# A change to a kernel

A Trainium2 kernel in raw Bass. Each change is traced through the code before it is run; then its result is given, and at the end why.

## The inputs

From the reference program:

~~~python
kernel_name = 'mk_recurrent_d2_jaxref_r8_55c615'
~~~

The reference program's inputs, by name, type and shape:

~~~text
L0_attn_x: float32 [1, 2048, 128]
L0_attn_w_dw: float32 [128, 3]
L0_attn_w_pw: float32 [128, 128]
L0_attn_w_qkv: float32 [384, 128]
L0_attn_w_o: float32 [128, 128]
L0_attn_w_gate: float32 [128, 128]
L0_attn_b_gate: float32 [128]
L0_attn_ln_g: float32 [128]
L0_attn_ln_b: float32 [128]
L0_attn_w_moe_gate: float32 [4, 128]
L0_attn_w1: float32 [4, 512, 128]
L0_attn_b1: float32 [4, 512]
L0_attn_w2: float32 [4, 128, 512]
L0_attn_b2: float32 [4, 128]
L0_ffn_Wg: float32 [128, 16]
L0_ffn_W1: float32 [16, 128, 256]
L0_ffn_b1: float32 [16, 256]
L0_ffn_W2: float32 [16, 256, 128]
L0_ffn_b2: float32 [16, 128]
L1_attn_qkv: float32 [128, 3, 16, 64]
L1_attn_q_bias: float32 [16, 64]
L1_attn_positional: float32 [32, 16, 64]
L1_attn_out_kernel: float32 [1024, 128]
L1_attn_out_bias: float32 [128]
L1_ffn_W_r: float32 [128, 128]
L1_ffn_W_k: float32 [128, 128]
L1_ffn_W_v: float32 [128, 128]
L1_ffn_mu_r: float32 [128]
L1_ffn_mu_k: float32 [128]
~~~

## The kernel

This version passes the check below. Parts that the changes do not touch are left out, as marked.

~~~python
from contextlib import ExitStack
import numpy as np
import concourse.bass as bass
from concourse import mybir
F32 = mybir.dt.float32
BF16 = mybir.dt.bfloat16
F16 = mybir.dt.float16
ACT = mybir.ActivationFunctionType
ALU = mybir.AluOpType
AX_X = mybir.AxisListType.X
AX_XY = mybir.AxisListType.XY
P = 128
T = 2048
D = 128
NT = T // P
CW = 512
NC = T // CW
TPC = CW // P
HEADS, HS, FREQS = 16, 64, 32
PAIRS = HEADS // 2
VW = 2 * HS + 1
# ... lines 22 to 26 left out
MH, MD = 16, 8
# ... lines 28 to 35 left out
B_TILES = [(c, j) for c in range(NC) for j in range(TPC * (c + 1))]
A_TILES = [(i, cc) for i in range(NT) for cc in range(i // TPC + 1)]
NB = len(B_TILES)
LEAD = 10
def a_end(c):
# ... lines 41 to 52 stand in the diff
    items = {n: [] for n in range(SLOTS)}
    items[4].append(("turn", -1, 3))
    items[7].append(("project", -1, 3))
    for n, a in enumerate(A_SLOTS):
        if last and a[0] == 2:
            continue
        for c in range(NC):
            if a[1] == a_end(c) - 1 and n + 2 < SLOTS:
                items[n + 2].append(("maxima", a[0], c))
    if not last:
        n = LEAD + 5
# ... lines 64 to 69 left out
        assert n <= NB
# ... lines 71 to 90 left out
def ahead(p):
    return isinstance(p, int) and p == -1
def layernorm(dve, step, s_ln, s_sqrt, tok, stats, mv, vare, std, rstd, newt):
# ... lines 94 to 99 left out
    dve.tensor_scalar(vare[:], mv[:, :, 1], EPS, None, ALU.add).then_inc(s_ln, 1)
# ... lines 101 to 107 left out
def mixer0(nc, dram, keep, t0):
    ident = keep["ident"]
    x_tok, xn_tok, xnT, x2T = t0["x_tok"], t0["xn_tok"], t0["xnT"], t0["x2T"]
    with ExitStack() as ctx:
        def sb(name, shape, dt=F32):
            return ctx.enter_context(nc.sbuf_tensor(name, shape, dt))
        def sem(name):
            return ctx.enter_context(nc.semaphore(name))
# ... lines 116 to 122 left out
        ones = sb("ones0", [P, CW])
# ... lines 124 to 133 left out
        last = sb("last0", [P, MD + 1])
        z = sb("z0", [P, 3, CW])
        den, attn = sb("den0", [P, CW]), sb("attn0", [P, CW])
        def banks(name, n):
            return [ctx.enter_context(nc.psum_tensor(f"{name}{i}", [P, CW], F32)) for i in range(n)]
# ... lines 139 to 145 left out
        s_sum, s_relu, s_exp, s_phi = sem("rot_summed"), sem("phi_relu"), sem("phi_exp"), sem("phi_done")
# ... lines 147 to 167 left out
        def _(sp):
            for c in range(NC):
                a = slice(TPC * c, TPC * (c + 1))
                sp.dma_start(x_tok[:, a, :], dram["x"].rearrange("(n p) d -> p n d", p=P)[:, a, :]).then_inc(s_x, 16)
            for dst, src in ((w_dw, "w_dw"), (w_sq, "w_sq"), (cos, "cos0"), (sin, "sin0"), (b_gate, "b_gate"),
                             (w_vrep, "w_vrep"), (sel, "sel0")):
                sp.dma_start(dst[:], dram[src]).then_inc(s_w, 16)
            for name in ("wq", "wk", "wv", "bq"):
                sp.dma_start(keep[name][:], dram[name]).then_inc(s_later, 16)
            sp.dma_start(keep["wo"][:, 1:, :], dram["wo"]).then_inc(s_later, 16)
            for name in LATER:
                sp.dma_start(t0[name][:], dram[name]).then_inc(s_later, 16)
# ... lines 180 to 247 left out
        def _(act):
# ... lines 249 to 253 left out
            def projections(c, m):
                if m in (3, 5):
# ... lines 256 to 259 left out
                    act.activation(neg[:, j, :], neg[:, j, :], ACT.Exp, scale=-1.0).then_inc(s_exp, 1)
# ... lines 261 to 276 left out
            for c in range(NC):
                if c + 1 < NC:
                    first_tap(c + 1)
                for m in range(SC):
                    g = SC * c + m
                    act.wait_ge(s_cum, g + 1)
                    act.activation(last[:, m:m + 1], cum[:, g % 3, CW - 1:CW], ACT.Copy).then_inc(s_last, 1)
# ... lines 284 to 286 left out
        def _(pool):
            def projections(c, m):
# ... lines 289 to 296 left out
                elif m in (2, 4):
# ... lines 298 to 300 left out
                    pool.tensor_tensor(qk[:, j, :], qk[:, j, :], qk2[:, j, :], ALU.add).then_inc(s_sum, 1)
# ... lines 302 to 315 left out
        def _(dve):
# ... lines 317 to 321 left out
            def projections(c, m):
                if m == 0:
                    yc = y[:, c % 2, :]
                    dve.wait_ge(s_tap, 2 * c + 1)
                    dve.scalar_tensor_tensor(yc, xnT[:, span(c, 1)], w_dw[:, 1:2], yc, ALU.mult, ALU.add).then_inc(s_tap, 1)
                    dve.wait_ge(s_tap, 2 * c + 2)
                    dve.scalar_tensor_tensor(yc, xnT[:, span(c, 2)], w_dw[:, 2:3], yc, ALU.mult, ALU.add).then_inc(s_y, 1)
# ... lines 329 to 342 left out
                elif m in (5, 7):
                    j = (m - 5) // 2
                    dve.wait_ge(s_exp, 2 * c + j + 1)
                    if c >= 2:
                        dve.wait_ge(s_z, SC * (c - 1))
                    dve.scalar_tensor_tensor(phi[:, c % 2, j, :], qk[:, j, :], 0.0, neg[:, j, :], ALU.max,
                                             ALU.add).then_inc(s_phi, 1)
            def finish(c, m):
# ... lines 351 to 360 left out
                elif m == 7:
# ... lines 362 to 365 left out
                    dve.tensor_tensor(x2T[:, span(c)], x2T[:, span(c)], x1T[:, span(c, 1)], ALU.add).then_inc(s_x2, 1)
# ... lines 367 to 371 left out
            dve.memset(last[:], 0.0).then_inc(s_last, 1)
# ... lines 373 to 382 left out
            for c in range(NC):
# ... lines 384 to 386 left out
                for m in range(SC):
# ... lines 388 to 402 left out
                    dve.tensor_tensor_scan(cum[:, g % 3, :], ones[:], src, last[:, m:m + 1], ALU.mult,
                                           ALU.add).then_inc(s_cum, 1)
# ... lines 405 to 410 left out
def experts0(nc, dram, keep, t0):
    x_tok, W1, W2, be1, be2 = (t0[n] for n in ("x_tok", "W1", "W2", "be1", "be2"))
    ident = keep["ident"]
    xn_tok, xnT, x2T, s_tok = t0["xn_tok"], t0["xnT"], t0["x2T"], t0["s_tok"]
    slot, y_tok, xe = t0["slot"], t0["y_tok"], t0["xe"]
    with ExitStack() as ctx:
        def sb(name, shape, dt=F32):
            return ctx.enter_context(nc.sbuf_tensor(name, shape, dt))
        def sem(name):
            return ctx.enter_context(nc.semaphore(name))
# ... lines 421 to 463 left out
        wq, wk, wv, wo, wpos, bpos, bq, ones, sigma = (keep[n] for n in ("wq", "wk", "wv", "wo", "wpos", "bpos", "bq", "ones", "sigma"))
# ... lines 465 to 493 left out
        UNITS = [(i, cc) for i in range(NT) for cc in range(NC)]
# ... lines 495 to 499 left out
        def _(sp):
# ... lines 501 to 504 left out
            sp.dma_start(xe[:], dram["xe_rows"].rearrange("(n p) d -> p n d", p=P)).then_inc(s_xe, 16)
            sp.wait_ge(s_rh, RE)
            for dst, src in ((wqT, "wqT"), (pblk, "pblk")):
                sp.dma_start(dst, dram[src]).then_inc(s_turn_w, 16)
# ... lines 509 to 531 left out
        def _(pe):
# ... lines 533 to 576 left out
            def route_rows():
                for _ in range(PER_HB):
# ... lines 579 to 581 left out
                    i, cc = UNITS[u]
# ... lines 583 to 586 left out
                    pe.matmul(R[u % 2][:], ohT[:, i * P:(i + 1) * P], mvT[:, span(cc)], start=True, stop=True).then_inc(s_r, 1)
# ... lines 588 to 655 left out
            def column_sums(squares):
                for k in range(2):
                    pe.matmul(R[k][:], ones[:], squares[:, k * CW:(k + 1) * CW], start=True, stop=True).then_inc(s_hn1, 1)
            def weights1(n):
                if n == ROUTED_AT + 1:
                    pe.wait_ge(s_sq, 1)
                    pe.wait_ge(s_ye, XC)
                    for k in range(2):
                        pe.matmul(R[k][:], ones[:], sq[:, k * CW:(k + 1) * CW], start=True, stop=True).then_inc(s_nsum, 1)
# ... lines 665 to 701 left out
        def _(act):
# ... lines 703 to 746 left out
            for n in range(len(GROUPS)):
# ... lines 748 to 763 left out
                elif n == ROUTED_AT + 4:
                    act.wait_ge(s_wp, 3)
                    act.activation(bpos[:], G[0][:, 0:PAIRS], ACT.Copy).then_inc(s_wpc, 1)
# ... lines 767 to 772 left out
        def _(dve):
# ... lines 774 to 820 left out
            def count_rows():
# ... lines 822 to 824 left out
                i, cc = UNITS[u]
# ... lines 826 to 857 left out
            def add(n):
# ... lines 859 to 869 left out
            for c in range(NC):
                k = ("B2", c)
                dve.wait_ge(s_g, number[k] + 1)
                dve.tensor_tensor(s_tok[:, tiles(c), :], t4(bank(k)[:]), s_tok[:, tiles(c), :], ALU.add).then_inc(s_b2, 1)
                dve.wait_ge(s_b2, c + 1)
                dve.sem_inc(s_gf[number[k] % 2], 1)
            def routed():
                for e in range(RE):
                    dve.wait_ge(s_ry, e + 1)
                    dve.tensor_scalar(yeT[:, e * CAP:(e + 1) * CAP], G[e % 2][:, 0:CAP], be2[:, e:e + 1], None,
                                      ALU.add).then_inc(s_yT, 1)
# ... lines 881 to 884 left out
            def column_tops(first, which):
                for k in range(2):
                    dve.wait_ge(s_hn1, first + k + 1)
                    out = top2[:, which, k * H2:(k + 1) * H2]
                    if which < 2:
                        dve.tensor_reduce(out, R[k][:].rearrange("p (h d) -> p h d", d=HS), AX_X, ALU.max).then_inc(s_hr1, 1)
# ... lines 891 to 906 left out
            def scales():
# ... lines 908 to 928 left out
                for h in range(2):
                    at = slice(HS * h, HS * (h + 1))
                    dve.tensor_tensor(bq[at, :], bq[at, :], by_q[at, :].rearrange("p (j h) -> p j h", h=2)[:, :, h], ALU.mult)
                dve.wait_ge(s_wpc, 3)
                for s in range(4):
                    at = slice(FREQS * s, FREQS * (s + 1))
# ... lines 935 to 961 left out
            for c in range(NC):
# ... lines 963 to 966 left out
                dve.tensor_tensor(x_tok[:, tiles(c), :], x_tok[:, tiles(c), :], g[:, tiles(c), :], ALU.add).then_inc(s_end, 1)
# ... lines 968 to 977 left out
        for name, shape, dt in (
                ("x_tok", [P, NT, D], F32), ("xn_tok", [P, NT, D], F32), ("s_tok", [P, NT, D], F32),
                ("x2T", [P, T], F32), ("xnT", [P, T + 2], F32), ("slot", [P, NT], I32),
                ("wg", [P, RE], F32), ("rank_order", [P, RE], F32), ("below", [P, P], F32),
                ("ln_g", [P, 1], F32), ("ln_b", [P, 1], F32), ("w_mg", [P, ME], F32),
                ("w1", [P, ME * HB, P], F32), ("b1", [P, ME * HB], F32),
# ... lines 984 to 993 left out
def setup1(nc, dram, keep, x1_tok):
    ident, xT = keep["ident"], keep["xT"]
    with ExitStack() as ctx:
        def sb(name, shape, dt=F32):
            return ctx.enter_context(nc.sbuf_tensor(name, shape, dt))
        def sem(name):
            return ctx.enter_context(nc.semaphore(name))
# ... lines 1001 to 1037 left out
        def _(sp):
            sp.dma_start(dram["x1_kept"], x1_tok[:].rearrange("p n d -> p (n d)")).then_inc(s_st, 16)
# ... lines 1040 to 1042 left out
            sp.dma_start(dram["gate_kept"], gate[:].rearrange("p n d -> p (n d)")).then_inc(s_st, 16)
# ... lines 1044 to 1049 left out
        def _(dve):
# ... lines 1051 to 1062 left out
            dve.tensor_scalar(vare[:], mv[:, :, 1], EPS, None, ALU.add).then_inc(s_ln, 1)
# ... lines 1064 to 1073 left out
            for c in range(NC):
# ... lines 1075 to 1077 left out
                dve.scalar_tensor_tensor(xk[:, a:b], diff[:, a:b], mu[:, 1:2], xT[:, a:b], ALU.mult,
                                         ALU.add).then_inc(s_mix, 1)
                dve.scalar_tensor_tensor(xr[:, a:b], diff[:, a:b], mu[:, 0:1], xT[:, a:b], ALU.mult,
                                         ALU.add).then_inc(s_mix, 1)
# ... lines 1082 to 1090 left out
        def _(act):
            act.wait_ge(s_ln, 1)
            act.activation(std[:], vare[:], ACT.Sqrt).then_inc(s_sqrt, 1)
            for c in range(NC):
                act.wait_ge(s_turn, c + 1)
                act.activation(xT[:, 1 + c * CW:1 + (c + 1) * CW], B[c % 2][:], ACT.Copy).then_inc(s_xT, 1)
# ... lines 1097 to 1107 left out
        def _(pe):
# ... lines 1109 to 1127 left out
            for c in range(NC):
                if c >= 2:
                    pe.wait_ge(s_rkv, c - 1)
                for i in range(TPC):
                    t = c * CW + i * P
# ... lines 1133 to 1140 stand in the diff
    QHI, QLO, KHI, KLO = range(4)
    with ExitStack() as ctx:
        def sb(name, shape, dt=F32):
            return ctx.enter_context(nc.sbuf_tensor(name, shape, dt))
        def sem(name):
            return ctx.enter_context(nc.semaphore(name))
# ... lines 1147 to 1151 left out
        stage_pos = sb("stage_pos", [P, T], F16)
        stage_v = sb("stage_v", [P, NT, 2, VW], F16)
        pair_wq = sb("pair_wq", [P, P])
# ... lines 1155 to 1165 stand in the diff
        osb = sb("osb", [P, 2, TPC, VW])
        rsum = sb("rsum", [P, 2, TPC])
        oadd = sb("oadd", [P, TPC, HS])
        otok = sb("otok", [P, NT, P])
        oT = sb("oT", [P, CW])
        S = [ctx.enter_context(nc.psum_tensor(f"S{i}", [P, CW], F32)) for i in range(2)]
        A = [ctx.enter_context(nc.psum_tensor(f"A{i}", [P, CW], F32)) for i in range(2)]
        O = ctx.enter_context(nc.psum_tensor("O", [P, 2, CW], F32))
# ... lines 1174 to 1179 stand in the diff
        s_st = sem("scores")
# ... lines 1181 to 1190 stand in the diff
        s_rec = sem("sums_inverted")
        s_oad = sem("outputs_joined")
        s_otok = sem("outputs_scaled")
# ... lines 1194 to 1205 left out
        for last in (False, True):
            items, k = plan_items(last), 0
            plan[last] = {}
            for n in range(SLOTS):
                plan[last][n] = []
                for (kind, rel, c) in items[n]:
                    plan[last][n].append((kind, rel, c, (base_n + k, (k + base_n) % 2, base_bank[(k + base_n) % 2] + k // 2)))
                    k += 1
            if not last:
# ... lines 1215 to 1222 left out
        PRO_A = NB - LEAD
        PER_A = len(A_SLOTS)
        HIGHS = 4 * NC
# ... lines 1226 to 1231 stand in the diff
            full = prob[:, m % PB, 0:w]
            engine.wait_ge(s_exp, SLOTS * p + m + 1)
            engine.tensor_tensor(plow[:, m % PB, 0:w], full, full.bitcast(BF16).rearrange("p (q e) -> p q e", e=2)[:, :, 1],
                                 ALU.subtract).then_inc(done, 1)
        def column(t, p):
            return t[:, p:p + 1] if isinstance(p, int) else t[:, bass.ds(p, 1)]
        block = ctx.enter_context(nc.Block())
# ... lines 1239 to 1244 stand in the diff
                for k in (QHI, QLO):
                    r = k * 2 * FREQS + FREQS * h
                    sp.dma_start(heads[h][k][HS:RH, a:b], stage_pos[r:r + FREQS, a:b]).then_inc(s_move[c], 16)
# ... lines 1248 to 1253 left out
            def move_max(h, c, tok, p):
                _, b, before = count(tok, p)
                sp.wait_ge(s_free[b], before + 1)
                sp.dma_start(heads[h][QHI][RH:KR, c * CW:(c + 1) * CW], mrow[:, c, :]).then_inc(s_mrow[c], 16)
            def staged(last_tok, before_tok, p):
                for tok in (last_tok, before_tok):
                    _, b, before = count(tok, p)
                    sp.wait_ge(s_free[b], before + 1)
            sp.wait_ge(s_init, 1)
            for c in range(NC):
                last = [x[3] for x in pro_items if x[2] == c][-2:]
# ... lines 1265 to 1270 left out
            sp.dma_start(acc[:], dram["out_bias"]).then_inc(s_const, 16)
            for (_, _, c, tok) in pro_max:
                move_max(0, c, tok, 0)
            def pair(p, last):
                items = plan[last]
                preps = [x[3] for n in range(SLOTS) for x in items[n] if x[0] in ("q", "k", "pos", "v", "possum")]
                for n in range(SLOTS):
# ... lines 1278 to 1280 left out
                    if n == NB - 1 and not last:
                        staged(preps[-1], preps[-2], p)
                        sp.wait_ge(s_st, SLOTS * p + NB)
                        sp.wait_ge(s_pv, SLOTS * p + NB)
                        move_head(0)
                if not last:
# ... lines 1287 to 1293 stand in the diff
            pair(PAIRS - 1, True)
            for c in range(NC):
                sp.wait_ge(s_fin, 2 * c + 2)
# ... lines 1297 to 1300 left out
        def _(pool):
            def weights(p, p_next, first):
                if not first:
                    pool.wait_ge(s_item, base_n + PER * p)
                at = slice(p_next * P, (p_next + 1) * P) if isinstance(p_next, int) else bass.ds(p_next * P, P)
                pool.tensor_copy(pair_wq[:], wq[:, at])
                pool.tensor_copy(pair_wk[:], wk[:, at])
                pool.tensor_copy(pair_b[:, 0:1], column(bq, p_next))
                pool.tensor_copy(pair_b[:, 1:2], column(bpos, p_next))
                pool.tensor_copy(pair_wpos[:], wpos[:, at]).then_inc(s_pair, 1)
            def scale(k, h, c, g):
                pool.wait_ge(s_oev, g + 2)
                pool.wait_ge(s_otok, g + 1)
                at = (slice(None), slice(TPC * c, TPC * (c + 1)), slice(HS * h, HS * (h + 1)))
                pool.tensor_tensor(oadd[:], osb[:, k, :, 0:HS], osb[:, k, :, HS + 1:VW], ALU.add).then_inc(s_oad, 1)
                pool.wait_ge(s_oad, g + 1)
                pool.wait_ge(s_rec, g + 1)
                pool.tensor_tensor(otok[at], oadd[:], rsum[:, k, :].unsqueeze(2).to_broadcast([P, TPC, HS]),
# ... lines 1319 to 1324 stand in the diff
            pool.wait_ge(s_const, 16)
            table = acc[HS:RH, :, :].rearrange("p n d -> p (n d)")
            for h in (0, 1):
# ... lines 1328 to 1335 left out
            pool.sem_inc(s_otok, 1)
            def pair(p, last):
                if not last:
# ... lines 1339 to 1344 stand in the diff
                        h, (c, j) = m // NB, B_TILES[m % NB]
                        if j == TPC * (c + 1) - 1:
                            if h == 0 and c == 0:
# ... lines 1348 to 1354 stand in the diff
            return next(x[3] for n in range(SLOTS) for x in items[n] if x[0] == "pos" and x[2] == c)
        def turn_item(items, rel, c):
            return next(x[3] for n in range(SLOTS) for x in items[n] if x[:3] == ("turn", rel, c))
        @block.tensor
        def _(pe):
            def item(kind, rel, c, tok, p, pos_tok=None, turn_tok=None):
                _, b, before = count(tok, max(p, 0) if isinstance(p, int) else p)
                if not isinstance(before, int) or before > 0:
                    pe.wait_ge(s_free[b], before)
                out = M[b]
                a0, a1 = c * CW, (c + 1) * CW
                if kind in ("q", "k", "pos"):
# ... lines 1367 to 1369 left out
                    ins = pe.matmul(out[:], w[:], xT[:, 1 + a0:1 + a1], start=True, stop=True)
                elif kind == "possum":
                    _, b2, before2 = count(pos_tok, max(p, 0) if isinstance(p, int) else p)
                    pe.wait_ge(s_free[b2], before2 + 1)
                    ins = pe.matmul(out[0:2 * FREQS, :], fold[:], turned[:], start=True, stop=True)
                elif kind == "v":
                    w = wv[:, (p + 1) * P:(p + 2) * P] if isinstance(p, int) else wv[:, bass.ds((p + 1) * P, P)]
                    for i in range(TPC):
# ... lines 1378 to 1388 stand in the diff
                    for i in range(TPC):
                        ins = pe.transpose(out[:, i * P:(i + 1) * P], otok[:, TPC * c + i, :], ident[:])
                elif kind == "project":
                    _, b2, before2 = count(turn_tok, p)
                    pe.wait_ge(s_free[b2], before2 + 1)
                    w = wo[:, p + 1 + rel, :] if isinstance(p, int) else wo[:, bass.ds(p + (1 + rel), 1), :]
                    for i in range(TPC):
                        ins = pe.matmul(out[:, i * P:(i + 1) * P], oT[:, i * P:(i + 1) * P], w, start=True, stop=True)
                ins.then_inc(s_item, 1)
            def row_scores(h, a, g):
                i, cc = A_TILES[a]
# ... lines 1400 to 1420 stand in the diff
            def values(h, c, j, n):
                r = max(0, j - TPC * c)
                high = prob[:, n % PB, :].bitcast(BF16).rearrange("p (q e) -> p q e", e=2)
                for s in range(r, TPC):
                    cs = slice((s - r) * P, (s - r + 1) * P)
                    at = (s % 2) * VW
                    done = j == TPC * c + s
                    pe.matmul(O[:, s // 2, at:at + VW], high[:, cs, 1], vh[h][:, j, :], start=(j == 0 and s % 2 == 0),
                              stop=False, skip_group_check=True)
                    ins = pe.matmul(O[:, s // 2, at:at + HS + 1], plow[:, n % PB, cs], vh[h][:, j, 0:HS + 1], start=False,
                                    stop=done, skip_group_check=True)
# ... lines 1432 to 1436 left out
            for a in range(PRO_A):
                i, cc = A_TILES[a]
                if i % TPC == 0 and cc == 0:
                    pe.wait_ge(s_move[i // TPC], 2 * MOVES)
                if a >= 2:
                    pe.wait_ge(s_max, a - 1)
# ... lines 1443 to 1446 left out
            def pair(p, last):
                items = plan[last]
                def score_tile(n):
                    h, (c, j) = n // NB, B_TILES[n % NB]
                    if n >= 2:
                        pe.wait_ge(s_exp, SLOTS * p + n - 1)
# ... lines 1453 to 1455 left out
                def row_tile(n):
                    rel, a = A_SLOTS[n]
                    if not (last and rel == 2):
                        i, cc = A_TILES[a]
                        if i % TPC == 0 and cc == 0 and rel > 0:
                            pe.wait_ge(s_move[i // TPC], 2 * MOVES * (p + 1) + (MOVES if rel == 2 else 0))
                        pe.wait_ge(s_max, PRO_A + PER_A * p + n - 1)
                        row_scores(rel % 2, a, PRO_A + n)
                def value_tile(m):
# ... lines 1465 to 1470 left out
                    pe.wait_ge(s_low_pool if pool else s_low, split_before(SLOTS - 1, pool) * p + split_before(m, pool))
                    values(h, c, j, m)
                for n in range(0, SLOTS + DRAIN, 2):
                    two = (n, n + 1)
                    for k in two:
                        if k < SLOTS:
                            score_tile(k)
                    for k in two:
                        if k < SLOTS:
                            row_tile(k)
                            for (kind, rel, c, tok) in items[k]:
                                item(kind, rel, c, tok, p, pos_tok=pos_item(items, c) if kind == "possum" else None,
                                     turn_tok=turn_item(items, rel, c) if kind == "project" else None)
# ... lines 1484 to 1490 stand in the diff
                item(kind, rel, c, (tok[0] - PER * (PAIRS - 1), tok[1], tok[2] - PER // 2 * (PAIRS - 1)), PAIRS - 1,
                     turn_tok=(fin_items[0][3][0], fin_items[0][3][1], fin_items[0][3][2] - PER // 2 * (PAIRS - 1)))
        @block.scalar
        def _(act):
            def item(kind, rel, c, tok, p, highs):
                it = max(p, 0) if isinstance(p, int) else p
# ... lines 1497 to 1501 left out
                if kind in ("q", "k"):
                    if not ahead(p) and kind == "q":
# ... lines 1504 to 1508 left out
                elif kind == "possum":
                    act.activation(stage_pos[0:2 * FREQS, a0:a1], M[b][0:2 * FREQS, :], ACT.Copy).then_inc(s_high, 1)
# ... lines 1511 to 1527 left out
            def pair(p, last):
                for n in range(SLOTS + DRAIN):
                    if n < SLOTS:
                        h, (c, j) = n // NB, B_TILES[n % NB]
                        w = CW - max(0, j - TPC * c) * P
                        if n % NB == 0:
                            act.activation(pair_s[:, h:h + 1], column(sigma, 2 * p + h), ACT.Copy).then_inc(s_sig, 1)
                            act.wait_ge(s_sig, 2 * p + h + 1)
                        act.wait_ge(s_st, SLOTS * p + n + 1)
                        if n >= PB:
                            act.wait_ge(s_pv, SLOTS * p + n - PB + 1)
                        act.activation(prob[:, n % PB, 0:w], S[n % 2][:, 0:w], ACT.Exp,
                                       scale=pair_s[:, h:h + 1]).then_inc(s_exp, 1)
                        for (kind, rel, c, tok) in plan[last][n]:
                            item(kind, rel, c, tok, p, 0)
                    if n >= DRAIN:
                        m = n - DRAIN
                        h, (c, j) = m // NB, B_TILES[m % NB]
                        if j == TPC * (c + 1) - 1:
                            g = NC * h + c
                            act.wait_ge(s_pv, SLOTS * p + m + 1)
                            if g > 0:
# ... lines 1550 to 1556 stand in the diff
            act.wait_ge(s_item, tok[0] + 1)
            act.activation(oT[:], M[tok[1]][:], ACT.Copy).then_inc(s_free[tok[1]], 1)
        @block.vector
        def _(dve):
            def item(kind, rel, c, tok, p, high):
                it = max(p, 0) if isinstance(p, int) else p
# ... lines 1563 to 1567 left out
                if kind == "pos":
                    ins = dve.scalar_tensor_tensor(turned[:], M[b][:], pair_b[:, 1:2], angle[:, a0:a1], ALU.add, ALU.mult)
                elif kind == "project":
                    s = acc[:, TPC * c:TPC * (c + 1), :]
                    ins = dve.tensor_tensor(s, M[b][:].rearrange("p (n d) -> p n d", d=D), s, ALU.add)
                else:
                    dve.wait_ge(s_high, HIGHS * (p + 1) + high + 1)
                    if kind == "q":
                        ins = dve.scalar_tensor_tensor(stage[QLO][:, a0:a1], M[b][:], pair_b[:, 0:1], stage[QHI][:, a0:a1],
                                                       ALU.add, ALU.subtract)
                    elif kind == "k":
                        ins = dve.tensor_tensor(stage[KLO][:, a0:a1], M[b][:], stage[KHI][:, a0:a1], ALU.subtract)
                    elif kind == "possum":
                        ins = dve.tensor_tensor(stage_pos[2 * FREQS:4 * FREQS, a0:a1], M[b][0:2 * FREQS, :],
                                                stage_pos[0:2 * FREQS, a0:a1], ALU.subtract)
                    elif kind == "v":
                        t = slice(TPC * c, TPC * (c + 1))
                        ins = dve.tensor_tensor(stage_v[:, t, :, HS + 1:VW], M[b][:].rearrange("p (n h d) -> p n h d", n=TPC, h=2),
                                                stage_v[:, t, :, 0:HS], ALU.subtract)
                ins.then_inc(s_free[b], 1)
            def row_max(h, a, g, p, head):
# ... lines 1589 to 1608 stand in the diff
            def pair(p, last):
                high = 0
                for n in range(SLOTS + DRAIN + 1):
                    if 1 <= n <= SLOTS and not on_pool(n - 1):
                        split(dve, n - 1, p, s_low)
                    if n < SLOTS:
                        rel, a = A_SLOTS[n]
                        if not (last and rel == 2):
                            row_max(rel % 2, a, PRO_A + n, p, 2 * p + rel)
                        for (kind, rel, c, tok) in plan[last][n]:
                            item(kind, rel, c, tok, p, high)
                            high += kind in ("q", "k", "possum", "v")
                    if n >= DRAIN + 1:
                        m = n - DRAIN - 1
                        h, (c, j) = m // NB, B_TILES[m % NB]
# ... lines 1624 to 1630 stand in the diff
            for c in range(NC):
                s = acc[:, TPC * c:TPC * (c + 1), :].rearrange("p n d -> p (n d)")
                if c == NC - 1:
                    tok = fin_items[1][3]
                    dve.wait_ge(s_item, tok[0] + 1)
                    dve.tensor_tensor(s, M[tok[1]][:], s, ALU.add).then_inc(s_free[tok[1]], 1)
                else:
                    tok = next(x[3] for n in range(SLOTS) for x in plan[True][n] if x[:3] == ("project", 0, c))
                    tok = (tok[0], tok[1], count(tok, PAIRS - 1)[2])
                dve.wait_ge(s_free[tok[1]], tok[2] + 1)
                dve.tensor_tensor(s, s, xT[:, c * CW:(c + 1) * CW], ALU.mult).then_inc(s_fin, 1)
                dve.wait_ge(s_fin, 2 * c + 1)
                dve.tensor_tensor(s, s, angle[:, c * CW:(c + 1) * CW], ALU.add).then_inc(s_fin, 1)
def load_constants(nc, dram, keep):
    with ExitStack() as ctx:
        s_tables = ctx.enter_context(nc.semaphore("tables_loaded"))
        s_ones = ctx.enter_context(nc.semaphore("ones_set"))
# ... lines 1648 to 1654 stand in the diff
            sp.wait_ge(s_ones, 1)
# ... lines 1656 to 1663 stand in the diff
SCRATCH = [("x1_kept", [P, T]), ("gate_kept", [P, T]), ("xe_rows", [SLOT_ROWS, D]), ("ye_rows", [SLOT_ROWS, D])]
def build(nc, dram, out):
    for name, shape in SCRATCH:
        dram[name] = nc.dram_tensor(name, shape, F32, kind="Internal").ap()
    with ExitStack() as ctx:
        keep = {}
        for name, shape, dt in KEEP_BOTH + KEEP_L1:
            keep[name] = ctx.enter_context(nc.sbuf_tensor("keep_" + name, shape, dt))
        load_constants(nc, dram, keep)
        before_attention1(nc, dram, keep)
        attention1(nc, dram, keep, out)
def tables():
    f = np.float32
    i = np.arange(P)
    out = {}
    inv = (f(1.0) / np.power(f(10000.0), np.arange(0, MD, 2, dtype=f) / f(MD))).astype(f)
    theta = (np.arange(T, dtype=f)[:, None] * inv[None]).astype(np.float64)
    r = i % MD
    out["cos0"] = np.cos(theta)[:, r // 2].T.astype(f)
    out["sin0"] = (np.sin(theta)[:, r // 2] * np.where(r % 2 == 0, -1, 1)[None]).T.astype(f)
    same = (i // MD)[:, None] == (i // MD)[None]
    out["sel0"] = np.stack([same & (r[None] == m) for m in range(MD)] + [same], 1).astype(f)
    out["rank_order"] = np.broadcast_to(RE - np.arange(RE, dtype=f), (P, RE))
    out["below"] = (i[None] < i[:, None]).astype(f)
    w = 1250.0 ** (-(np.arange(0, FREQS, 2)) / FREQS)
    angle = w[:, None] * np.arange(T)[None]
    s, c = np.sin(angle), np.cos(angle)
    out["angle"] = np.concatenate([s, s, s, s, c, -c, c, -c]).astype(f)
    out["ktab"] = (np.concatenate([c, s]) * K_TOP).astype(f)
    fold = np.zeros((P, 2 * FREQS), f)
    fold[i, i % (2 * FREQS)] = 1
# ... lines 1695 to 1703 stand in the diff
    out["x"] = a["L0_attn_x"][0]
    out["w_dw"] = a["L0_attn_w_dw"]
    wq, wk, wv = (a["L0_attn_w_qkv"][D * k:D * (k + 1)] for k in range(3))
    swap = np.arange(D) ^ 1
    out["w_sq"] = np.stack([a["L0_attn_w_pw"].T, wq.T, wq.T[:, swap], wk.T, wk.T[:, swap], a["L0_attn_w_gate"].T,
                            a["L0_attn_w_o"].T], 1)
    values = wv.T.reshape(D, MH, MD).transpose(0, 2, 1)
    out["w_vrep"] = np.repeat(values[:, :, :, None], MD, 3).reshape(D, MD, P)
# ... lines 1712 to 1742 left out
def kernel(**inputs):
# ... lines 1744 to 1746 left out
    arrays, dram = {}, {}
    host = {**layout({k: np.asarray(v) for k, v in inputs.items()}), **tables()}
    for name, a in host.items():
        a = np.ascontiguousarray(a)
        arrays["in_" + name] = a
        dram[name] = nc.dram_tensor("in_" + name, a.shape, mybir.dt.from_np(a.dtype), kind="ExternalInput").ap()
# ... lines 1753 to 1756 left out
~~~

## The check

Each version is built for the chip and then run in the instruction-level simulator with its race detector on. The run must end, and the outputs must be finite and agree with the reference within bounds. A version can fail by a data race, a semaphore race, a deadlock, NaN or inf, wrong values, a read of memory that it has not written, or a refusal by the build. The simulator fills memory that was never written with NaN and refuses most reads of bytes that still belong to an earlier tile.

## Change 1, to the kernel above

~~~diff
--- before.py
+++ after.py
@@ -41,12 +41,12 @@
     return sum(i // TPC + 1 for i in range(TPC * (c + 1)))
 SLOTS = 2 * NB
 PB = 6
-POOL_EVERY = 4
 DRAIN = 4
 A_SLOTS = ([(0, NB - LEAD + n) for n in range(LEAD)] + [(1, n) for n in range(NB)]
            + [(2, n) for n in range(NB - LEAD)])
 def on_pool(n):
-    return n % POOL_EVERY == 2
+    c, j = B_TILES[n % NB]
+    return j >= TPC * c
 def split_before(n, pool):
     return sum(on_pool(k) == pool for k in range(n + 1))
 def plan_items(last):
@@ -1133,8 +1133,7 @@
                     ins = pe.matmul(B[6 + c % 2][:, i * P:(i + 1) * P], kact[:, t:t + P], ffw[:, 2, :], start=True, stop=True)
                 ins.then_inc(s_kv, 1)
 def attention1(nc, dram, keep, out_dram):
-    ident, identh, ones, xT, fold, angle = (keep[n] for n in ("ident", "identh", "ones", "xT", "fold", "angle"))
-    mask_rows, mask_cols = keep["mask_rows"], keep["mask_cols"]
+    ident, ones, xT, fold, angle = (keep[n] for n in ("ident", "ones", "xT", "fold", "angle"))
     wq, wk, wv, wo, wpos, bpos, bq, sigma = (keep[n] for n in ("wq", "wk", "wv", "wo", "wpos", "bpos", "bq", "sigma"))
     RH = HS + FREQS
     KR = RH + 1
@@ -1155,11 +1154,14 @@
         pair_wk = sb("pair_wk", [P, P])
         pair_wpos = sb("pair_wpos", [P, P])
         pair_b = sb("pair_b", [P, 2])
+        tick = sb("tick", [P, 2])
         pair_s = sb("pair_s", [P, 2])
         turned = sb("turned", [P, CW])
         acc = sb("acc", [P, NT, D])
         negm = sb("negm", [P, 2, NT])
         part = sb("part", [P, 2, TPC])
+        junk = sb("junk", [P, 2, CW], BF16)
+        mask_rows = sb("mask_rows", [P, CW + P], BF16)
         mrow = sb("mrow", [TPC, NC, P], F16)
         prob = sb("prob", [P, PB, CW])
         plow = sb("plow", [P, PB, CW], F16)
@@ -1174,6 +1176,7 @@
         M = [ctx.enter_context(nc.psum_tensor(f"M{i}", [P, CW], F32)) for i in range(2)]
         s_const = sem("const_loaded")
         s_init = sem("buffers_set")
+        s_mask = sem("mask_loaded")
         s_item = sem("item_sums")
         s_free = [sem(f"item_out{i}") for i in range(2)]
         s_high = sem("item_high")
@@ -1181,10 +1184,10 @@
         s_exp = sem("exps")
         s_low = sem("lows")
         s_low_pool = sem("lows_pool")
+        s_cut = sem("diagonals_cut")
         s_pv = sem("values_added")
         s_a = sem("row_scores")
         s_max = sem("row_maxima")
-        s_neg = sem("joined_maxima")
         s_pair = sem("pair_weights")
         s_sig = sem("pair_scales")
         s_oev = sem("outputs_copied")
@@ -1226,6 +1229,15 @@
         def count(tok, p):
             n, b, before = tok
             return n + 1 + PER * p, b, before + (PER // 2) * p
+        CUTS = split_before(SLOTS - 1, True)
+        def cut(pool, m, p):
+            n = CUTS * p + split_before(m, True)
+            at = prob[:, m % PB, 0:P]
+            pool.wait_ge(s_exp, SLOTS * p + m + 1)
+            pool.tensor_tensor(tick[:, 1:2], tick[:, 0:1], tick[:, 0:1], ALU.mult)
+            pool.affine_select(at, at, pattern=[[1, P]], compare_op=ALU.is_ge, fill=0.0, base=0,
+                               channel_multiplier=-1).then_inc(s_cut, 1)
+            pool.wait_ge(s_cut, n)
         def split(engine, m, p, done):
             c, j = B_TILES[m % NB]
             w = CW - max(0, j - TPC * c) * P
@@ -1239,6 +1251,7 @@
         @block.sync
         def _(sp):
             sp.dma_start(acc[HS:RH, :, :].rearrange("p n d -> p (n d)"), dram["ktab"]).then_inc(s_const, 16)
+            sp.dma_start(mask_rows[:], dram["mask_rows"]).then_inc(s_mask, 16)
             def move_chunk(h, c):
                 a, b = c * CW, (c + 1) * CW
                 sp.dma_start(rows[h][0:HS, :, a:b], stage_rows[HS * h:HS * (h + 1), :, a:b]).then_inc(s_move[c], 16)
@@ -1287,7 +1300,7 @@
                     sp.wait_ge(s_st, SLOTS * (p + 1))
                     sp.wait_ge(s_pv, SLOTS * (p + 1))
                     move_head(1)
-            with sp.Fori(0, PAIRS - 1) as p:
+            for p in range(PAIRS - 1):
                 pair(p, False)
             sp.dma_start(angle[:], dram["x1_kept"]).then_inc(s_back, 16)
             sp.dma_start(xT[:, 0:T], dram["gate_kept"]).then_inc(s_back, 16)
@@ -1319,6 +1332,7 @@
                                    ALU.mult).then_inc(s_otok, 1)
             for h in (0, 1):
                 ins = pool.memset(stage_v[:, :, h, HS:HS + 1], 1.0)
+            pool.memset(tick[:], 0.0)
             ins.then_inc(s_init, 1)
             weights(0, 0, True)
             pool.wait_ge(s_pair, 1)
@@ -1339,6 +1353,7 @@
                     weights(p, p + 1, False)
                 for n in range(SLOTS + DRAIN + 2):
                     if n < SLOTS and on_pool(n):
+                        cut(pool, n, p)
                         split(pool, n, p, s_low_pool)
                     m = n - DRAIN - 2
                     if m >= 0:
@@ -1348,7 +1363,7 @@
                                 first_turn = plan[last][4][0][3]
                                 pool.wait_ge(s_item, count(first_turn, p)[0])
                             scale(c % 2, h, c, 2 * NC * p + NC * h + c)
-            with pool.Fori(0, PAIRS - 1) as p:
+            for p in range(PAIRS - 1):
                 pair(p, False)
             pair(PAIRS - 1, True)
         def pos_item(items, c):
@@ -1378,11 +1393,7 @@
                         ins = pe.matmul(out[:, i * P:(i + 1) * P], xT[:, 1 + a0 + i * P:1 + a0 + (i + 1) * P], w,
                                         start=True, stop=True)
                 elif kind == "maxima":
-                    head = 2 * p + rel
-                    if c == 0:
-                        pe.wait_ge(s_max, a_end(0) if ahead(p) else PRO_A + PER_A * p + {1: LEAD, 2: LEAD + NB}[rel] + a_end(0))
-                    else:
-                        pe.wait_ge(s_neg, (NT - TPC) * (0 if ahead(p) else head) + TPC * c)
+                    pe.wait_ge(s_max, a_end(c) if ahead(p) else PRO_A + PER_A * p + {0: LEAD - NB, 1: LEAD, 2: LEAD + NB}[rel] + a_end(c))
                     ins = pe.transpose(out[0:TPC, 0:P], negm[:, rel % 2, TPC * c:TPC * (c + 1)], ident[:])
                 elif kind == "turn":
                     pe.wait_ge(s_otok, 2 * NC * p + (NC + c + 2 if rel == 0 else 1))
@@ -1400,21 +1411,15 @@
                 out = A[g % 2]
                 diagonal = cc == i // TPC
                 w = (i % TPC + 1) * P if diagonal else CW
-                if diagonal:
-                    pe.matmul(out[:, w - P:w], identh[:], mask_rows[:], start=True, stop=False, skip_group_check=True)
                 pe.matmul(out[:, 0:w], heads[h][QHI][0:RH, i * P:(i + 1) * P], heads[h][KHI][0:RH, cc * CW:cc * CW + w],
-                          start=not diagonal, stop=True, skip_group_check=True).then_inc(s_a, 1)
+                          start=True, stop=True).then_inc(s_a, 1)
             def scores(h, c, j, n):
                 r = max(0, j - TPC * c)
                 w = CW - r * P
                 out = S[n % 2]
                 qh, ql, kh, kl = heads[h]
                 q0, q1, k0, k1 = (c + 1) * CW - w, (c + 1) * CW, j * P, (j + 1) * P
-                diagonal = j >= TPC * c
-                if diagonal:
-                    pe.matmul(out[:, 0:P], identh[:], mask_cols[:], start=True, stop=False, skip_group_check=True)
-                pe.matmul(out[:, 0:w], kh[0:KR, k0:k1], qh[0:KR, q0:q1], start=not diagonal, stop=False,
-                          skip_group_check=True)
+                pe.matmul(out[:, 0:w], kh[0:KR, k0:k1], qh[0:KR, q0:q1], start=True, stop=False, skip_group_check=True)
                 pe.matmul(out[:, 0:w], kl[0:RH, k0:k1], qh[0:RH, q0:q1], start=False, stop=False, skip_group_check=True)
                 pe.matmul(out[:, 0:w], kh[0:RH, k0:k1], ql[0:RH, q0:q1], start=False, stop=True,
                           skip_group_check=True).then_inc(s_st, 1)
@@ -1484,7 +1489,7 @@
                     for k in two:
                         if 0 <= k - DRAIN < SLOTS:
                             value_tile(k - DRAIN)
-            with pe.Fori(0, PAIRS - 1) as p:
+            for p in range(PAIRS - 1):
                 pair(p, False)
             pair(PAIRS - 1, True)
             for (kind, rel, c, tok) in fin_items:
@@ -1550,7 +1555,7 @@
                                 act.wait_ge(s_otok, 2 * NC * p + g)
                             act.activation(osb[:, c % 2, :, :].rearrange("p (a b) v -> p a (b v)", a=2),
                                            O[:, :, 0:2 * VW], ACT.Copy).then_inc(s_oev, 1)
-            with act.Fori(0, PAIRS - 1) as p:
+            for p in range(PAIRS - 1):
                 pair(p, False)
             pair(PAIRS - 1, True)
             kind, rel, c, tok = fin_items[0]
@@ -1589,20 +1594,27 @@
                 i, cc = A_TILES[a]
                 w = (i % TPC + 1) * P if cc == i // TPC else CW
                 dve.wait_ge(s_a, g + 1 + PER_A * p)
-                joins = (NT - TPC) * head + i - TPC
-                if cc == 0 and i >= TPC and not (isinstance(joins, int) and joins < 2):
-                    dve.wait_ge(s_neg, joins - 1)
-                out = negm[:, h, i:i + 1] if i < TPC else part[:, i % 2, cc:cc + 1]
-                dve.tensor_reduce(out, A[g % 2][:, 0:w], AX_X, ALU.max, negate=i < TPC).then_inc(s_max, 1)
-                if cc == i // TPC and i >= TPC:
-                    dve.wait_ge(s_max, g + 1 + PER_A * p)
-                    dve.tensor_reduce(negm[:, h, i:i + 1], part[:, i % 2, 0:cc + 1], AX_X, ALU.max, negate=True).then_inc(s_neg, 1)
+                last = cc == i // TPC
+                out = negm[:, h, i:i + 1] if last else part[:, i % 2, cc:cc + 1]
+                before = 3e38
+                if g + PER_A * p >= 2:
+                    dve.wait_ge(s_max, g - 1 + PER_A * p)
+                if cc > 0:
+                    dve.wait_ge(s_max, g + PER_A * p)
+                    before = part[:, i % 2, cc - 1:cc]
+                if cc == 0 and not last:
+                    dve.tensor_reduce(out, A[g % 2][:, 0:w], AX_X, ALU.max, negate=True).then_inc(s_max, 1)
+                else:
+                    add = mask_rows[:, CW + P - w:CW + P] if last else mask_rows[:, 0:w]
+                    dve.tensor_tensor_reduce(junk[:, g % 2, 0:w], A[g % 2][:, 0:w], add, -1.0, before, ALU.add, ALU.min,
+                                             out).then_inc(s_max, 1)
             high = 0
             for (kind, rel, c, tok) in pro_items:
                 item(kind, rel, c, tok, -1, high)
                 if kind == "v" and c < 2:
                     dve.memset(heads[c][KHI][RH:KR, :], M_UNIT)
                 high += kind != "pos"
+            dve.wait_ge(s_mask, 16)
             for a in range(PRO_A):
                 row_max(0, a, a, 0, 0)
             dve.wait_ge(s_const, 32)
@@ -1624,7 +1636,7 @@
                         if j == TPC * (c + 1) - 1:
                             dve.wait_ge(s_oev, 2 * NC * p + NC * h + c + 2)
                             dve.reciprocal(rsum[:, c % 2, :], osb[:, c % 2, :, HS]).then_inc(s_rec, 1)
-            with dve.Fori(0, PAIRS - 1) as p:
+            for p in range(PAIRS - 1):
                 pair(p, False)
             pair(PAIRS - 1, True)
             dve.wait_ge(s_back, 32)
@@ -1648,7 +1660,7 @@
         block = ctx.enter_context(nc.Block())
         @block.sync
         def _(sp):
-            names = ("ident", "identh", "mask_rows", "mask_cols", "fold")
+            names = ("ident", "fold")
             for n in names:
                 sp.dma_start(keep[n][:], dram[n]).then_inc(s_tables, 16)
             sp.wait_ge(s_tables, 16 * len(names))
@@ -1656,8 +1668,7 @@
         @block.vector
         def _(dve):
             dve.memset(keep["ones"][:], 1.0).then_inc(s_ones, 1)
-KEEP_BOTH = [("ident", [P, P], F32), ("identh", [P, P], BF16), ("mask_rows", [P, P], BF16),
-             ("mask_cols", [P, P], BF16), ("ones", [P, P], F32), ("fold", [P, 2 * FREQS], F32)]
+KEEP_BOTH = [("ident", [P, P], F32), ("ones", [P, P], F32), ("fold", [P, 2 * FREQS], F32)]
 KEEP_L1 = [("wq", [P, HEADS * HS], F32), ("wk", [P, HEADS * HS], F32), ("wv", [P, HEADS * HS], F32),
            ("wpos", [P, PAIRS * P], F32), ("bpos", [P, PAIRS], F32), ("bq", [P, PAIRS], F32), ("sigma", [P, HEADS], F32),
            ("wo", [P, PAIRS + 1, D], F32), ("xT", [P, T + 1], F32), ("angle", [P, T], F32)]
@@ -1695,9 +1706,7 @@
     out["fold"] = fold
     bf16 = mybir.dt.np(BF16)
     out["ident"] = np.eye(P, dtype=f)
-    out["identh"] = np.eye(P).astype(bf16)
-    out["mask_rows"] = np.where(i[None] > i[:, None], -1e30, 0).astype(bf16)
-    out["mask_cols"] = np.where(i[None] < i[:, None], -1e30, 0).astype(bf16)
+    out["mask_rows"] = np.concatenate([np.zeros((P, CW)), np.where(i[None] > i[:, None], -1e30, 0)], 1).astype(bf16)
     return out
 def layout(a):
     out = {}
~~~

### Trace

1. The hunks, in order.
- `on_pool(n)` becomes true for diagonal tiles, `j >= TPC * c`; `POOL_EVERY` goes.
- `identh` and `mask_cols` leave `keep`; new SBUF: `tick` [128,2] fp32, `junk` [128,2,512] bf16, `mask_rows` [128,640] bf16.
- Semaphores: `s_mask` and `s_cut` added, `s_neg` removed.
- New `cut`: a Pool multiply on `tick`, then `affine_select` in place on `prob[:, m % PB, 0:P]`.
- SP loads `mask_rows` on `s_mask`.
- All five `Fori` loops become Python loops, so `p` is an int.
- Pool gains `memset(tick[:], 0.0)` and calls `cut` before `split`.
- PE "maxima" waits on `s_max` only; the mask matmuls in `row_scores` and `scores` go, with `start=True` on the first real matmul.
- `row_max` becomes a running minimum through `tensor_tensor_reduce`; DVE waits `s_mask >= 16`.
- Tables: `mask_rows` is 512 zero columns plus the triangle.

2. Constants. NT=16, NC=4, TPC=4, NB=4+8+12+16=40, SLOTS=80, PRO_A=30, PER_A=80. `a_end` is 4, 12, 24, 40. Diagonal tiles of a head are n=0-3, 8-11, 20-23, 36-39, so CUTS=32.

3. `tick`: who writes it, and what orders the read? The only writer of `tick[:, 0:1]` is `pool.memset(tick[:], 0.0)`. It has no `then_inc`: `ins.then_inc(s_init, 1)` hangs on the earlier `stage_v` memset, which `ins` still names. The first read is in `cut` for p=0, m=0. In between, Pool runs `weights(0, 0, True)`, whose last copy carries `.then_inc(s_pair, 1)`, and then `pool.wait_ge(s_pair, 1)`. That is a wait on a Pool instruction issued after the memset, so the memset has later Pool work and a completion wait behind it. The Trainium skill, "GPSIMD Engine Reference", says each core takes its own 16 partitions of each instruction in turn, and the hazard it names is a read of partitions written by another core. Here the `s_pair` wait stands between the memset and the read, so the read is covered.

4. Do successive writes of `tick[:, 1:2]` race? Cut k writes it and then issues `affine_select(...).then_inc(s_cut, 1)`, and `pool.wait_ge(s_cut, n)` follows before cut k+1. For p=0, m=0: n=1. For p=0, m=8: n=5. For p=7, m=79: n=224+32=256, equal to the number of cuts issued. The wait always names the instruction just issued, which closes this.

5. `prob` on a diagonal tile. ACT writes `prob[:, n % 6, 0:w]` and increments `s_exp`. `cut` waits `s_exp >= 80p+m+1` and edits columns 0:128; `split` reads them after the `s_cut` wait. PE's `value_tile` waits `s_low_pool` at `split_before(79, True)*p + split_before(m, True)`, which follows the new `on_pool`: 32p+1 at m=0. The lines that define `pool` there (1465-1470) are left out. ACT's rewrite waits `s_pv >= 80p+n-5`, which follows the values matmuls and so the cut. Every diagonal tile is on Pool, so DVE never splits an uncut tile. `affine_select` touches SBUF only, which is legal for GpSimd.

6. The mask of `cut`. Partition is key k, column is query q, and the expression is q - k, kept where it is >= 0 and filled with 0 otherwise. The old `mask_cols` put -1e30 where `i[None] < i[:, None]`, which is column < partition, the same set.

7. What does Exp see now? Before, a future key had -1e30 added in `S` and Exp gave 0. Now `S` holds the raw score of the future key minus the row maximum, and that maximum is still causal, because `add` masks the diagonal in `row_max`. So for k > q the argument `sigma*(s[q,k] - max over allowed keys)` can be positive. For query 0 the allowed set is one key, against 127 future keys in the tile. The fp32 Exp overflows once the argument passes about 88.7. The kernel computes row maxima in a separate pass and splits q and k into high and low fp16 halves, which suggests scores of wide range. The input scale is not printed. If the spread exceeds 88.7, `act.activation(prob[...], S[...], ACT.Exp, ...)` writes inf into `prob` before the cut. The fill then replaces those elements before `split` and PE read them, so the output would be finite, but inf would have turned up on the way and would be an input of `affine_select`.

8. `row_max` values. For i=0, cc=0: last, w=128, `add = mask_rows[:, 512:640]`, result min(3e38, -(A+mask)) = -max. For i=5: cc=0 gives `part[:,1,0]` = -max by the negated reduce; cc=1 has w=256, `add = mask_rows[:, 384:640]`, 128 zeros and then the triangle, and the minimum with `before` gives -max overall. For i=15, cc=1: `add = mask_rows[:, 0:512]`, all zeros. This holds if -1.0 scales the sum and `before` seeds the reduce; the Trainium skill does not say how this builder orders its arguments. One input is in PSUM and one in SBUF, which respects the one-PSUM-input rule. 3e38 is finite in fp32, and 1e30 fits bf16.

9. `row_max` ordering. With G = g+80p, instruction G raises `s_max` to G+1. `before` comes from G-1 and is waited by `s_max >= G`. `junk[:, g % 2]` was last written by G-2 at the latest and is waited by `s_max >= G-1`. A `part[:, i % 2, 0]` rewrite for row i+2 comes at least two tiles after row i's last read, since rows from 4 up have two or more tiles, so G-1 covers it. The increment now rests on an instruction with an accumulator output; whether it covers `out` depends on the builder's lowering, which is not printed.

10. The "maxima" wait. rel=0, c=3, p=0: 30 + (10-40) + 40 = 40, and tile a=39 of head 0 sits at n=9, g=39, count 40. rel=1, c=1: 30+10+12 = 52, tile a=11 at n=21, g=51, count 52. rel=2, c=2: 30+50+24 = 104, tile a=23 at n=73, g=103. All agree. In the last pair rel=2 is skipped at the end only, so earlier counts stand. The removed `s_neg` wait guarded only `part`, handled in step 9.

11. PSUM. Each `A` and `S` group has its own bank and opens with `start=True` over 0:w, and the later matmuls cover the same columns. `mask_rows` is first read after `dve.wait_ge(s_mask, 16)`.

12. Deadlock and unrolling. Pool now handles four tiles in a row, each waiting on `s_exp`; ACT at n waits `s_pv` for n-6, and PE's value tile m needs split m, issued at Pool step m. `scale` for m runs at step m+6, after cut m+6 where tile m+6 is diagonal; that cut needs Exp m+6, which needs scores m+6 and, of the values, only those up to m. ACT's next `s_otok` wait comes at least four tiles later. No cycle forms. The int branches of `column`, `weights` and `item` index `p+1 <= 7`, in range; `ahead(p)` is true only at -1. SBUF gains 2048+1280+8 bytes and loses 768; the total cannot be formed from the printed lines.

13. Weighing. The waits and counts close, and the mask algebra matches. The open item is step 7, an Exp of unmasked future scores against a causal maximum, met at the first tile of pair 0 if the score spread is wide. Below it rank a refusal of `tensor_tensor_reduce` or of space, and a race report on `tick` or the accumulator output. The forecast is inf in `prob`, with a pass as the next most likely result.

Verdict before the run: it produces NaN or inf (chance of passing: 36 in 100).

### Result

The version passed the check. It also gave the right result on a Trainium2 chip.

## Why change 1 passed

A near version failed with a data race:

~~~text
RaceCondition: Single-core race (core 0)
WRITE(junk) without proper synchronization with prior op WRITE(junk) which is DVE instruction #600, but this WRITE is only synchronized with DVE instructions through #597.
Prior Instruction I-8274 : DVE TENSOR_TENSOR_REDUCE_ADD_MIN wait:S[row_scores]>=1 out=[dt.bfloat16@junk_set:[[512, 128], [1, 128]], dt.float32@negm_set:[[32, 128], [1, 1]]] in=[dt.float32@A0_set:[[512, 128], [1, 128]], dt.bfloat16@mask_rows_set+512:[[640, 128], [1, 128]], 300000000000000000000000000000000000000, -1] isa_opcode=174 verify=True op_name=TENSOR_TENSOR_REDUCE_ADD_MIN rd1_en=True subdim=0 shape=CustomDveShape.TTSS imm2=0.0 row=1 perf_max=0 stateful=False 
[cut]
~~~

From that version to this one (the hunks that bear on the fault; 5 others are left out):

~~~diff
--- before.py
+++ after.py
@@ -1161,5 +1161,5 @@
         negm = sb("negm", [P, 2, NT])
         part = sb("part", [P, 2, TPC])
-        junk = sb("junk", [P, CW], BF16)
+        junk = sb("junk", [P, 2, CW], BF16)
         mask_rows = sb("mask_rows", [P, CW + P], BF16)
         mrow = sb("mrow", [TPC, NC, P], F16)
@@ -1598,4 +1598,6 @@
                 out = negm[:, h, i:i + 1] if last else part[:, i % 2, cc:cc + 1]
                 before = 3e38
+                if g + PER_A * p >= 2:
+                    dve.wait_ge(s_max, g - 1 + PER_A * p)
                 if cc > 0:
                     dve.wait_ge(s_max, g + PER_A * p)
@@ -1605,5 +1607,5 @@
                 else:
                     add = mask_rows[:, CW + P - w:CW + P] if last else mask_rows[:, 0:w]
-                    dve.tensor_tensor_reduce(junk[:, 0:w], A[g % 2][:, 0:w], add, -1.0, before, ALU.add, ALU.min,
+                    dve.tensor_tensor_reduce(junk[:, g % 2, 0:w], A[g % 2][:, 0:w], add, -1.0, before, ALU.add, ALU.min,
                                              out).then_inc(s_max, 1)
             high = 0
~~~

Two places carry the risk. First, Exp now sees unmasked future keys. They lie only in columns `0:P` of a diagonal tile, `on_pool` sends every such tile to Pool, and `cut` fills them with 0. `pool.wait_ge(s_cut, n)` precedes `split`, and `value_tile` waits on the split's semaphore before `values`, so these entries are replaced before either reads them.

Second, every `tensor_tensor_reduce` in `row_max` writes `junk`. The deciding rule comes from the message: two DVE writes to the same bytes need synchronization, even on one engine. The prior instruction I-8274 is g=0 (`row_scores>=1`, `A0`, 128 columns, `mask_rows_set+512`). The later write is cut from the message; it is likely g=1 (i=1, cc=0, w=256). In the near version both write one `junk`, and the only `s_max` wait stands under `if cc > 0`.

This version writes `junk[:, g % 2, 0:w]` and adds `dve.wait_ge(s_max, g - 1 + PER_A * p)`. With G = g+80p, instruction G raises `s_max` to G+1, so the value G-1 means that G-2 has finished. Since 80 is even, G-2 is the latest possible writer of the same half. No printed line reads `junk`, so the near version's race is likely harmless on a chip (not run).

The trace in hindsight. Step 7 says "If the spread exceeds 88.7 ... writes inf into `prob` before the cut", and step 13 made that the forecast. One thing was assumed unchecked. It is a wide score spread, inferred from the max pass and the high/low split, although the step admits "The input scale is not printed".

The printed code closes the path to the output, provided the left-out lines of `value_tile` set `pool` from `on_pool`. `affine_select` with `fill=0.0` covers exactly the k > q entries, and `pool.wait_ge(s_cut, n)` precedes `split`, as steps 5 and 6 had shown. With every count closed, a fault resting on unprinted magnitudes should have ranked below a pass.

Step 9 closed the `junk` risk correctly. Step 12's "`p+1 <= 7`" is false for `wo[:, p + 1 + rel, :]`, which reaches 8 at p=7, rel=0. That is in range of `PAIRS + 1` = 9 and already happens in the earlier kernel. The bound is also false for `column(sigma, 2 * p + h)`, which reaches 15, in range of `HEADS` = 16. Step 12's "four tiles in a row" undercounts: n=36-39 run on into n=40-43, so Pool takes eight in a row. Step 10's "The removed `s_neg` wait guarded only `part`" holds for the DVE wait alone; PE's removed `s_neg` wait guarded `negm`, which the new `s_max` wait covers.

To carry over. When a causal mask moves from before Exp to a fill after it, check that the fill covers every future entry and is waited on before any other reader, and do not forecast overflow from an input scale that is not printed. When a fused reduce adds a throwaway output, check that each rewrite of it waits on the previous writer of the same bytes.
